# Static schedule constants for weight splitting, the recurrent thought chain and the final normalisation of a gated cross-attention and feed-forward kernel

A Trainium2 kernel in raw Bass, reviewed for correctness before it was run.

## The reference

~~~python
import numpy as np
import jax
import jax.numpy as jnp
def _softmax(x, axis=-1):
    return jax.nn.softmax(x, axis=axis)
def _gelu(x):
    return jax.nn.gelu(x, approximate=True)
def _silu(x):
    return jax.nn.silu(x)
def _sigmoid(x):
    return jax.nn.sigmoid(x)
def _layernorm(x, axis=-1, eps=1e-05):
    m = jnp.mean(x, axis=axis, keepdims=True)
    v = jnp.var(x, axis=axis, keepdims=True)
    return (x - m) / jnp.sqrt(v + eps)
def _scatter_add(tgt, idx, src, axis=0):
    return tgt.at[idx].add(src)
def _segment_sum(src, seg, n):
    return jax.ops.segment_sum(src, seg, n)
kernel_name = 'mk_flamingo_gated_d1_seqx_r8_376c1c'
def setup_inputs(seed: int=0):
    np.random.seed(seed)
    _w = jnp.asarray
    def _rec_inputs():
        import jax
        import jax.numpy as jnp
        _rk = jax.random.key(seed)
        x = -0.0002928 + 1 * jax.random.normal(jax.random.fold_in(_rk, 1), (4, 256, 256), jnp.float32)
        _lenS = 256 - jax.random.randint(jax.random.fold_in(_rk, 7), (4,), 0, max(1, 256 // 4) + 1, jnp.int32)
        _lenS2 = 256 - jax.random.randint(jax.random.fold_in(_rk, 8), (4,), 0, max(1, 256 // 4) + 1, jnp.int32)
        _ctx_512P = jax.random.normal(jax.random.fold_in(_rk, 11), (4, 16, 64), jnp.float32)
        _ctx_512c = jax.random.dirichlet(jax.random.fold_in(_rk, 511), 0.3 * jnp.ones((16,), jnp.float32), (4, 256))
        _ctx_512t = jnp.einsum('bsk,bkd->bsd', _ctx_512c, _ctx_512P)
        _ctx_512t = _ctx_512t * jax.lax.rsqrt(jnp.mean(jnp.square(_ctx_512t)) + 1e-12) * 0.953939
        ctx_512 = 0.000227908 + 0.99994 * (_ctx_512t + 0.3 * jax.random.normal(jax.random.fold_in(_rk, 611), (4, 256, 64), jnp.float32))
        _g = jax.random.normal(jax.random.fold_in(_rk, 9001), (2, 1), jnp.float32)
        _g = jnp.sign(_g) * jnp.maximum(jnp.abs(_g), 1.0) + (_g == 0) * 1.0
        g_xattn = _g[0]
        g_ffn = _g[1]
        return (x, ctx_512, g_xattn, g_ffn)
    x, ctx_512, g_xattn, g_ffn = _rec_inputs()
    def _L0_xattn_setup():
        import jax, jax.numpy as jnp
        import numpy as np
        B, S, L = (2, 128, 128)
        DIM_Q, H, K, D_C, D_CQ, R = (256, 16, 128, 64, 192, 64)
        def _rope_tables(seq_len, dim, dtype):
            inv_freq = 1.0 / 10000.0 ** (jnp.arange(0, dim, 2, dtype=dtype) / dim)
            t = jnp.arange(seq_len, dtype=dtype)
            freqs = t[:, None] * inv_freq[None, :]
            sin = jnp.repeat(jnp.sin(freqs), 2, axis=-1)
            cos = jnp.repeat(jnp.cos(freqs), 2, axis=-1)
            return (sin, cos)
        def _rotate_half(x):
            h = x.shape[-1] // 2
            return jnp.concatenate([-x[..., h:], x[..., :h]], axis=-1)
        key = jax.random.key(seed)
        ks = jax.random.split(key, 8)
        s_in = 1.0 / np.sqrt(DIM_Q)
        s_k = 1.0 / np.sqrt(K)
        s_cq = 1.0 / np.sqrt(D_CQ)
        s_c = 1.0 / np.sqrt(D_C)
        return {'hidden_q': jax.random.normal(ks[0], (B, S, DIM_Q), jnp.float32), 'kv_c': jax.random.normal(ks[1], (B, L, D_C), jnp.float32), 'Wq': jax.random.normal(ks[2], (H * K, DIM_Q), jnp.float32) * s_in, 'w_kc_q': jax.random.normal(ks[3], (H, K, D_CQ), jnp.float32) * s_k, 'w_kc_kv': jax.random.normal(ks[4], (H, K, D_C), jnp.float32) * s_k, 'W_qr': jax.random.normal(ks[5], (H, D_CQ, R), jnp.float32) * s_cq / np.sqrt(R), 'W_kr': jax.random.normal(ks[6], (H, D_C, R), jnp.float32) * s_c, 'Wo': jax.random.normal(ks[7], (DIM_Q, H * K), jnp.float32) * s_k}
    _L0_xattn_all = _L0_xattn_setup()
    _L0_xattn_in = {k: v for k, v in _L0_xattn_all.items() if k in ('Wq', 'w_kc_q', 'w_kc_kv', 'W_qr', 'W_kr', 'Wo')}
    del _L0_xattn_all
    def _L0_ffn_setup():
        import jax, jax.numpy as jnp
        import numpy as np
        EPS = 1e-06
        K_STEPS = 4
        USE_GATING = True
        def layer_norm(x, gamma, beta):
            mu = jnp.mean(x, axis=-1, keepdims=True)
            var = jnp.mean(jnp.square(x - mu), axis=-1, keepdims=True)
            return (x - mu) * jax.lax.rsqrt(var + EPS) * gamma + beta
        key = jax.random.key(seed)
        B, L, D, H = (4, 512, 256, 1024)
        ks = jax.random.split(key, 16)
        s = 0.02
        return {'x': jax.random.normal(ks[0], (B, L, D), dtype=jnp.float32), 'in_gamma': jnp.ones((D,), jnp.float32), 'in_beta': jnp.zeros((D,), jnp.float32), 'agg_w': jax.random.normal(ks[1], (D, D), jnp.float32) * s, 'agg_b': jnp.zeros((D,), jnp.float32), 'pn_gamma': jnp.ones((D,), jnp.float32), 'pn_beta': jnp.zeros((D,), jnp.float32), 'd1_w': jax.random.normal(ks[2], (D, H), jnp.float32) * s, 'd1_b': jnp.zeros((H,), jnp.float32), 'd2_w': jax.random.normal(ks[3], (H, D), jnp.float32) * s, 'd2_b': jnp.zeros((D,), jnp.float32), 'bc_w': jax.random.normal(ks[4], (D, D), jnp.float32) * s, 'bc_b': jnp.zeros((D,), jnp.float32), 'gate_w': jax.random.normal(ks[5], (D, D), jnp.float32) * s, 'gate_b': jnp.zeros((D,), jnp.float32), 'out_gamma': jnp.ones((D,), jnp.float32), 'out_beta': jnp.zeros((D,), jnp.float32)}
    _L0_ffn_all = _L0_ffn_setup()
    _L0_ffn_in = {k: v for k, v in _L0_ffn_all.items() if k in ('in_gamma', 'in_beta', 'agg_w', 'agg_b', 'pn_gamma', 'pn_beta', 'd1_w', 'd1_b', 'd2_w', 'd2_b', 'bc_w', 'bc_b', 'gate_w', 'gate_b', 'out_gamma', 'out_beta')}
    del _L0_ffn_all
    return {'x': x, 'ctx_512': ctx_512, 'g_xattn': g_xattn, 'g_ffn': g_ffn, 'L0_xattn_Wq': _L0_xattn_in['Wq'], 'L0_xattn_w_kc_q': _L0_xattn_in['w_kc_q'], 'L0_xattn_w_kc_kv': _L0_xattn_in['w_kc_kv'], 'L0_xattn_W_qr': _L0_xattn_in['W_qr'], 'L0_xattn_W_kr': _L0_xattn_in['W_kr'], 'L0_xattn_Wo': _L0_xattn_in['Wo'], 'L0_ffn_in_gamma': _L0_ffn_in['in_gamma'], 'L0_ffn_in_beta': _L0_ffn_in['in_beta'], 'L0_ffn_agg_w': _L0_ffn_in['agg_w'], 'L0_ffn_agg_b': _L0_ffn_in['agg_b'], 'L0_ffn_pn_gamma': _L0_ffn_in['pn_gamma'], 'L0_ffn_pn_beta': _L0_ffn_in['pn_beta'], 'L0_ffn_d1_w': _L0_ffn_in['d1_w'], 'L0_ffn_d1_b': _L0_ffn_in['d1_b'], 'L0_ffn_d2_w': _L0_ffn_in['d2_w'], 'L0_ffn_d2_b': _L0_ffn_in['d2_b'], 'L0_ffn_bc_w': _L0_ffn_in['bc_w'], 'L0_ffn_bc_b': _L0_ffn_in['bc_b'], 'L0_ffn_gate_w': _L0_ffn_in['gate_w'], 'L0_ffn_gate_b': _L0_ffn_in['gate_b'], 'L0_ffn_out_gamma': _L0_ffn_in['out_gamma'], 'L0_ffn_out_beta': _L0_ffn_in['out_beta']}
def reference(x, ctx_512, g_xattn, g_ffn, L0_xattn_Wq, L0_xattn_w_kc_q, L0_xattn_w_kc_kv, L0_xattn_W_qr, L0_xattn_W_kr, L0_xattn_Wo, L0_ffn_in_gamma, L0_ffn_in_beta, L0_ffn_agg_w, L0_ffn_agg_b, L0_ffn_pn_gamma, L0_ffn_pn_beta, L0_ffn_d1_w, L0_ffn_d1_b, L0_ffn_d2_w, L0_ffn_d2_b, L0_ffn_bc_w, L0_ffn_bc_b, L0_ffn_gate_w, L0_ffn_gate_b, L0_ffn_out_gamma, L0_ffn_out_beta):
    import jax
    import jax.numpy as jnp
    def _L0_xattn_ref(hidden_q, kv_c, Wq, w_kc_q, w_kc_kv, W_qr, W_kr, Wo):
        import jax, jax.numpy as jnp
        import numpy as np
        B, S, L = (2, 128, 128)
        DIM_Q, H, K, D_C, D_CQ, R = (256, 16, 128, 64, 192, 64)
        def _rope_tables(seq_len, dim, dtype):
            inv_freq = 1.0 / 10000.0 ** (jnp.arange(0, dim, 2, dtype=dtype) / dim)
            t = jnp.arange(seq_len, dtype=dtype)
            freqs = t[:, None] * inv_freq[None, :]
            sin = jnp.repeat(jnp.sin(freqs), 2, axis=-1)
            cos = jnp.repeat(jnp.cos(freqs), 2, axis=-1)
            return (sin, cos)
        def _rotate_half(x):
            h = x.shape[-1] // 2
            return jnp.concatenate([-x[..., h:], x[..., :h]], axis=-1)
        b, s, _ = hidden_q.shape
        l = kv_c.shape[1]
        q_hk = (hidden_q @ Wq.T).reshape(b, s, H, K)
        q_big = jnp.einsum('bshk,hkq->bshq', q_hk, w_kc_q)
        sin, cos = _rope_tables(l, D_C, kv_c.dtype)
        kv_rope = kv_c * cos[None] + _rotate_half(kv_c) * sin[None]
        q_r = jnp.einsum('bshq,hqr->bhsr', q_big, W_qr)
        k_r = jnp.einsum('bld,hdr->bhlr', kv_rope, W_kr)
        scores = jnp.einsum('bhsr,bhlr->bhsl', q_r, k_r)
        attn = jax.nn.softmax(scores, axis=-1)
        ctx_c = jnp.einsum('bhsl,bld->bhsd', attn, kv_rope)
        ctx_lat = jnp.einsum('bhsd,hkd->bshk', ctx_c, w_kc_kv)
        out = ctx_lat.reshape(b, s, H * K) @ Wo.T
        return out
    def _L0_ffn_ref(x, in_gamma, in_beta, agg_w, agg_b, pn_gamma, pn_beta, d1_w, d1_b, d2_w, d2_b, bc_w, bc_b, gate_w, gate_b, out_gamma, out_beta):
        import jax, jax.numpy as jnp
        import numpy as np
        EPS = 1e-06
        K_STEPS = 4
        USE_GATING = True
        def layer_norm(x, gamma, beta):
            mu = jnp.mean(x, axis=-1, keepdims=True)
            var = jnp.mean(jnp.square(x - mu), axis=-1, keepdims=True)
            return (x - mu) * jax.lax.rsqrt(var + EPS) * gamma + beta
        x_norm = layer_norm(x, in_gamma, in_beta)
        thought = x_norm[:, -1, :] @ agg_w + agg_b
        for _ in range(K_STEPS):
            t = layer_norm(thought, pn_gamma, pn_beta)
            t = jax.nn.gelu(t @ d1_w + d1_b, approximate=False)
            thought = thought + (t @ d2_w + d2_b)
        broadcast = (thought @ bc_w + bc_b)[:, None, :]
        if USE_GATING:
            gate = jax.nn.sigmoid(x @ gate_w + gate_b)
            out = x + gate * broadcast
        else:
            out = x + broadcast
        return layer_norm(out, out_gamma, out_beta)
    x = x + jnp.tanh(g_xattn[0]) * _L0_xattn_ref(_layernorm(x, axis=-1), ctx_512, L0_xattn_Wq, L0_xattn_w_kc_q, L0_xattn_w_kc_kv, L0_xattn_W_qr, L0_xattn_W_kr, L0_xattn_Wo)
    x = x + jnp.tanh(g_ffn[0]) * _L0_ffn_ref(_layernorm(x, axis=-1), L0_ffn_in_gamma, L0_ffn_in_beta, L0_ffn_agg_w, L0_ffn_agg_b, L0_ffn_pn_gamma, L0_ffn_pn_beta, L0_ffn_d1_w, L0_ffn_d1_b, L0_ffn_d2_w, L0_ffn_d2_b, L0_ffn_bc_w, L0_ffn_bc_b, L0_ffn_gate_w, L0_ffn_gate_b, L0_ffn_out_gamma, L0_ffn_out_beta)
    return x
_drawn_inputs = setup_inputs
def setup_inputs(seed=0):
    import zlib
    import numpy as np
    out = dict(_drawn_inputs(seed))
    spreads = {'L0_ffn_in_gamma': (1.0, 0.2),
     'L0_ffn_in_beta': (0.0, 0.516),
     'L0_ffn_agg_b': (0.0, 0.1),
     'L0_ffn_pn_gamma': (1.0, 0.2),
     'L0_ffn_pn_beta': (0.0, 0.469),
     'L0_ffn_d1_b': (0.0, 0.1),
     'L0_ffn_d2_b': (0.0, 0.1),
     'L0_ffn_bc_b': (0.0, 0.1),
     'L0_ffn_gate_b': (0.0, 0.658),
     'L0_ffn_out_gamma': (1.0, 0.2),
     'L0_ffn_out_beta': (0.0, 0.1)}
    factors = {}
    for name, (base, spread) in spreads.items():
        noise = np.random.default_rng([zlib.crc32(name.encode()), seed]).standard_normal(out[name].shape)
        drawn = base * np.exp(spread * noise) if base else spread * noise
        out[name] = jnp.asarray(drawn.astype(out[name].dtype))
    for name, factor in factors.items():
        out[name] = (out[name] * factor).astype(out[name].dtype)
    return out
~~~

## The kernel before

This version passed the check below.

Parts that the change does not touch are left out, as marked.

~~~python
from contextlib import ExitStack
import concourse.bass as bass
from concourse import mybir
F32 = mybir.dt.float32
F32R = mybir.dt.float32r
BF16 = mybir.dt.bfloat16
ALU = mybir.AluOpType
ACT = mybir.ActivationFunctionType
AX = mybir.AxisListType
P = 128
NB, S, D = 4, 256, 256
H, K, DC, DCQ, R = 16, 128, 64, 192, 64
HID = 1024
STEPS = 4
NU = NB * S // P
KB = D // P
LB = S // P
HG = 4
NG = H // HG
JQ = DCQ // 2
HB = HID // P
EPS_BLOCK, EPS_FFN = 1e-5, 1e-6
PROBS_BUFS = 3
OUT_BUFS = 3
Y_BUFS = 2
W_CHUNKS = 8
PARTS = 3
QB = P // NB
SLAB = (1, 0, 2, 3)
UNIT_START = (0.23, 3.95, 7.94, 11.93, 15.85, 19.98, 24.02, 27.94)
FOLD_A_START, FOLD_B_START = (0.36, 1.47, 1.99, 3.0), (-1.46, 0.47, 1.35, 3.28)
ONCE = {
    "kv_rope": -6.85, "g_tanh": 0.89, ("wkrT", 0): -3.4, ("wkrT", 1): -3.45, ("kvT", 0): -2.4, ("kvT", 1): -1.66,
    ("vecT", 0): 1.76,
}
FOLD_A = {
    ("wkcqT", 0): -4.13, ("wkcqT", 1): -3.73, "qrT": -3.2, "qk": -2.45, "foldAT": -1.91, "foldA": -1.55, "gq": 0.51,
}
FOLD_B = {
    ("woT", 0): 0.53, ("woT", 1): 0.8, "foldB": 3.2,
}
FIRST_PAIR = {
    "x_stats": -23.23, "x_norm": -2.53, "xT": -0.19,
}
PAIR = {
    "x_stats": -8.31, "x_norm": -6.76, "xT": -3.9, "gq": -3.26,
}
GQ_PITCH = 1.1
SMAX_FIRST_PAIR, SMAX = (2.1, 2.2), (1.56, 1.92)
Q_HI_LOAD, SHIFT_T = 5.16, 5.43
SCORE_LAG = 7.0
AFTER = {
    "st": 0.04, "pv": 1.37, ("ctxT", 0): 4.31, ("ctxT", 1): 5.15, "out": 5.95, "y_norm": 6.3, "yT": 6.66,
    "gate": 7.56,
}
AFTER_LAST = {
    "st": 0.41, "pv": 1.47, ("ctxT", 0): 3.08, ("ctxT", 1): 5.2, "out": 5.82, "y_norm": 6.65, "yT": 8.14,
    "gate": 10.77,
}
LAST_PITCH = 0.77
W_PARTS_START, W_PARTS_PITCH = 8.36, 1.01
THOUGHT_START = 26.04
THOUGHT_PITCH = (0.34, 0.38, 0.35, 0.35, 0.23, 0.31, 1.1, 0.34, 0.27, 0.31, 1.06, 0.44,
                 0.28, 0.08, 0.95, 0.01, 0.28, 0.01, 0.34, 0.91, 0.01, 0.01)
FINAL_LAG = (13.75, 21.86, 13.65, 5.68, 16.68, 12.96, 11.12, 16.13)
FINAL_PITCH, FINAL_NORM = 0.8, 1.13
MOVED = {
    ("ctxT", 0): -0.05, ("ctxT", 1): -0.02, ("ctxT", 3): -0.09, ("ctxT", 6): -0.02, ("f_norm", 0): 0.04,
    ("f_norm", 1): -0.14, ("f_norm", 3): -0.04, ("f_norm", 4): 0.33, ("f_norm", 7): 0.35, ("f_pre", 1): 0.13,
    ("f_pre", 3): 0.16, ("f_pre", 6): -0.17, ("f_pre", 7): -0.16, ("foldA", 1): 0.03, ("foldA", 2): 0.52,
    ("foldA", 3): 0.29, ("foldAT", 1): -0.16, ("foldAT", 2): -0.54, ("foldAT", 3): -0.0, ("gate", 1): 0.33,
    ("gate", 2): 1.07, ("gate", 4): -0.17, ("gate", 5): 0.03, ("gate", 7): -1.09, ("gq", 1): 0.21, ("gq", 2): 0.04,
    ("gq", 3): -0.08, ("kvT", 0): 0.31, ("out", 0): -0.51, ("out", 4): -0.12, ("pv", 0): -0.08, ("pv", 1): 0.02,
    ("pv", 2): 0.03, ("pv", 3): -0.01, ("q_hi_load", 1): 0.23, ("q_hi_load", 2): -0.47, ("q_hi_load", 3): 0.14,
    ("q_hi_load", 5): -0.13, ("q_hi_load", 6): -0.4, ("q_hi_load", 7): -1.06, ("qk", 0): 0.1, ("qk", 1): -0.01,
    ("qk", 2): -0.14, ("qk", 3): 0.35, ("qrT", 0): 0.34, ("qrT", 3): 0.15, ("shiftT", 0): 0.09, ("shiftT", 3): 0.02,
    ("shiftT", 6): 0.01, ("shiftT", 7): 0.04, ("smax", 2): 0.32, ("smax", 6): -0.05, ("st", 0): 0.02,
    ("st", 1): -0.05, ("st", 2): -0.57, ("st", 3): 0.11, ("st", 5): 0.63, ("st", 7): 0.01, ("vecT", 0): 0.07,
    ("w_parts", 0): 0.09, ("w_parts", 1): -0.02, ("wkcqT", 0): 0.1, ("wkcqT", 1): -0.03, ("wkcqT", 2): 0.0,
    ("wkrT", 0): -0.01, ("wkrT", 1): 0.11, ("woT", 0): -0.14, ("woT", 1): -0.29, ("woT", 3): -0.05,
    ("woT", 6): 0.14, ("xT", 0): -0.27, ("xT", 1): -0.08, ("xT", 3): 0.05, ("x_norm", 2): -0.02,
    ("x_norm", 5): 0.34, ("x_norm", 6): -0.28, ("x_norm", 7): -0.03, ("x_stats", 0): -1.05, ("x_stats", 1): 0.0,
    ("x_stats", 2): -0.07, ("x_stats", 5): 0.06, ("x_stats", 7): 0.13, ("yT", 0): 0.27, ("yT", 1): 0.03,
    ("yT", 3): -0.04, ("yT", 5): 0.74, ("yT", 6): 0.28, ("y_norm", 1): 0.01, ("y_norm", 2): 0.01,
    ("y_norm", 3): -0.08, ("y_norm", 4): 0.15, ("y_norm", 6): -0.21, ("y_stats", 0): 0.13, ("y_stats", 1): 0.1,
}
def mixed(u):
    return u < NU // 2
def x_tile(u):
    return SLAB[u] if mixed(u) else u
def first_row(u):
    if not mixed(u):
        return 0
    return S - 2 * QB * (1 + u // 2) + QB * (SLAB[u] % 2)
def kv_batch(u, g):
    return g if mixed(u) else u - NU // 2
def smax_order(u):
    return (0, 2, 4, 6, 1, 3, 5, 7) if mixed(u) else (0, 2, 1, 3, 4, 6, 5, 7)
def thought_pieces():
    pieces = [[("c_stats", 0)], [("c_norm", 0), ("thoughtT", 0)], [("agg", 0), ("c_stats", 1)]]
    for k in range(STEPS):
        pieces += [[("c_norm", k + 1), ("thoughtT", k + 1)], [("up", k)], [("down", k)]]
        pieces += [[("downT", k)] + ([("c_stats", k + 2)] if k + 1 < STEPS else [])]
    return pieces + [[("thoughtT", STEPS + 1)], [("bc", 0)], [("bc_rows", 0), ("bc_rows", 1), ("bc_rows", 2)]]
def make_plan():
    at = []
    def put(tick, *entry):
        at.append((tick + MOVED.get(entry[:2], 0), len(at), entry))
    for i in range(2):
        put(ONCE["wkrT", i], "wkrT", i)
    put(ONCE["kv_rope"], "kv_rope")
    put(ONCE["g_tanh"], "g_tanh")
    for i in range(2):
        put(ONCE["kvT", i], "kvT", i)
    put(ONCE["vecT", 0], "vecT", 0)
    for g in range(NG):
        for i in range(2):
            put(FOLD_A_START[g] + FOLD_A["wkcqT", i], "wkcqT", g, i)
        for name in ("qrT", "qk", "foldAT", "foldA"):
            put(FOLD_A_START[g] + FOLD_A[name], name, g)
        for i in range(2):
            put(FOLD_B_START[g] + FOLD_B["woT", i], "woT", 2 * g + i)
        put(FOLD_B_START[g] + FOLD_B["foldB"], "foldB", g)
    for U in range(NU // 2):
        start, pair = (UNIT_START[2 * U], PAIR) if U else (0, FIRST_PAIR)
        for u in (2 * U, 2 * U + 1):
            put(start + pair["x_stats"], "x_stats", u)
            put(start + pair["x_norm"], "x_norm", u)
        put(start + pair["xT"], "xT", U)
        for g in range(NG):
            put(start + g * GQ_PITCH + PAIR["gq"] if U else FOLD_A_START[g] + FOLD_A["gq"], "gq", U, g)
    for u in range(NU):
        for g in range(NG):
            for i in range(2):
                put(UNIT_START[u] + g + (SMAX if u > 1 else SMAX_FIRST_PAIR)[i], "smax", u, smax_order(u)[2 * g + i])
        put(UNIT_START[u] + Q_HI_LOAD, "q_hi_load", u)
        put(UNIT_START[u] + SHIFT_T, "shiftT", u)
        start = UNIT_START[u] + SCORE_LAG
        after, pitch = (AFTER_LAST, LAST_PITCH) if u == NU - 1 else (AFTER, 1)
        for g in range(NG):
            put(start + g * pitch, "st", u, g, 0)
            put(start + g * pitch + after["st"], "st", u, g, 1)
            put(start + g * pitch + after["pv"], "pv", u, g)
        for i in range(2):
            put(start + after["ctxT", i], "ctxT", u, i)
        put(start + after["out"], "out", u)
        put(start + after["out"], "y_stats", u)
        for name in ("y_norm", "yT", "gate"):
            put(start + after[name], name, u)
    for i in range(2 * W_CHUNKS):
        put(W_PARTS_START + W_PARTS_PITCH * i, "w_parts", i // W_CHUNKS, i % W_CHUNKS)
    tick = THOUGHT_START
    for n, piece in enumerate(thought_pieces()):
        for entry in piece:
            put(tick, *entry)
        tick += THOUGHT_PITCH[n]
    for u in range(NU):
        tick = max(tick + FINAL_PITCH, UNIT_START[u] + SCORE_LAG + FINAL_LAG[u])
        put(tick, "f_pre", u)
        put(tick + FINAL_NORM, "f_norm", u)
    return [entry for _, _, entry in sorted(at)]
RINGS = {
    "max_ring": ("wkrT", "qk", "foldAT", "smax"),
    "score_ring": ("wkcqT", "woT", "st"),
    "ctx_ring": ("qrT", "foldB", "pv"),
    "misc_ring": ("kvT", "xT", "vecT", "foldA", "gq", "shiftT", "ctxT", "out", "yT", "gate", "thoughtT", "agg",
                  "up", "down", "downT", "bc", "bc_rows"),
}
SPLIT = ("kvT", "xT", "foldA", "foldB", "gq", "ctxT")
STATS = ("x_stats", "y_stats", "c_stats", "f_pre")
def gated_cross_attention_ffn(nc, t, out):
    plan = make_plan()
    place, turn = {}, {}
    for r, (ring, stages) in enumerate(RINGS.items()):
        for n, entry in enumerate(e for e in plan if e[0] in stages):
            place[entry], turn[entry] = 2 * r + n % 2, n // 2
    def nth(stages):
        return {e: n + 1 for n, e in enumerate(e for e in plan if e[0] in stages)}
    split_n = nth(SPLIT)
    stats_n = nth(STATS)
    x_norm_n, y_norm_n, c_norm_n = nth(("x_norm",)), nth(("y_norm",)), nth(("c_norm",))
    f_norm_n = nth(("f_norm",))
    job = {e: n - 1 for e, n in stats_n.items()}
    jobs = len(job)
    with ExitStack() as ctx:
        def sb(name, shape, dt=F32, stack=ctx):
            return stack.enter_context(nc.sbuf_tensor(name, shape, dt))
        def sem(name):
            return ctx.enter_context(nc.semaphore(name))
        ps = ctx.enter_context(nc.psum_tensor("ps", [P, 8, 512], F32))
        consts = sb("consts", [P, P + 2 * LB * DC])
        ident = consts[:, 0:P]
        rope_cos = consts[:, P:P + LB * DC].rearrange("p (l d) -> p l d", l=LB)
        rope_sin = consts[:, P + LB * DC:P + 2 * LB * DC].rearrange("p (l d) -> p l d", l=LB)
        kv1 = sb("kv1", [P, NB, LB, DC + 1])
        kv_hi2 = sb("kv_hi2", [P, NB, S], F32R)
        kv_lo = sb("kv_lo", [P, NB, S], F32R)
        x = sb("x", [P, NU, D])
        xn = sb("xn", [P, 2, D])
        y = sb("y", [P, Y_BUFS, D])
        xT_hi = sb("xT_hi", [P, KB, 2 * P], F32R)
        xT_lo = sb("xT_lo", [P, KB, 2 * P], F32R)
        A_hi = sb("A_hi", [P, KB, H * DC], F32R)
        A_lo = sb("A_lo", [P, KB, H * DC], F32R)
        B_hi = sb("B_hi", [P, H // 2, D], F32R)
        B_lo = sb("B_lo", [P, H // 2, D], F32R)
        agg_w = sb("agg_w", [P, KB, D])
        bc_w = sb("bc_w", [P, KB, D])
        gate_w = sb("gate_w", [P, KB, D])
        vec_rows = sb("vec_rows", [16, P])
        vecs = sb("vecs", [P, 16])
        agg_b = sb("agg_b", [NB, D])
        d2_b = sb("d2_b", [NB, D])
        bc_b = sb("bc_b", [NB, D])
        gate_b = sb("gate_b", [P, D])
        out_gamma = sb("out_gamma", [P, D])
        out_beta = sb("out_beta", [P, D])
        g_raw = sb("g_raw", [P, 2])
        g_tanh = sb("g_tanh", [P, 2])
        bn6 = sb("bn6", [P, 2, 6])
        mean_var = sb("mean_var", [P, jobs, 2])
        var_eps = sb("var_eps", [P, jobs])
        rstd = sb("rstd", [P, jobs])
        minus_half = sb("minus_half", [P, 1])
        row_max = sb("row_max", [P, 2, H])
        shift = sb("shift", [H, 2, P], F32R)
        prob_sum_inv = sb("prob_sum_inv", [P, HG])
        yT = sb("yT", [P, KB, P])
        last_rows = sb("last_rows", [NB, D])
        thought = sb("thought", [NB, D])
        thought_bias = sb("thought_bias", [NB, D])
        thought_norm = sb("thought_norm", [NB, D])
        thoughtT = sb("thoughtT", [P, KB, NB])
        thoughtT_rest = sb("thoughtT_rest", [P, KB, NB])
        thoughtT_parts = sb("thoughtT_parts", [P, KB, PARTS * NB], BF16)
        hid_sum = sb("hid_sum", [P, HB, NB])
        hid_in = sb("hid_in", [P, HB, NB])
        hid = sb("hid", [P, HB, NB])
        hid_rest = sb("hid_rest", [P, HB, NB])
        hid_parts = sb("hid_parts", [P, HB, PARTS * NB], BF16)
        down_sumT = sb("down_sumT", [P, KB, NB])
        bc4 = sb("bc4", [NB, D])
        q_split = [sb("q_split0", [P, 2 * H * P], F32R)]
        q_hi = sb("q_hi", [P, 2, H * P], F32R)
        stage = ExitStack()
        ctxt = sb("ctxt", [P, NB, LB, DC], F32, stage)
        rope_t = sb("rope_t", [P, LB, DC], F32, stage)
        wkr = sb("wkr", [P, H // 2, R], F32, stage)
        wkrT = sb("wkrT", [R, H * DC], F32, stage)
        wqr = sb("wqr", [JQ, H, 2, R], F32, stage)
        wkcq = sb("wkcq", [P, H, DCQ], F32, stage)
        wkcqT = sb("wkcqT", [JQ, 2, HG, 2, P], F32, stage)
        qrT = sb("qrT", [R, 2, HG * P], F32, stage)
        qk = sb("qk", [P, 2, HG * DC], F32, stage)
        AT = sb("AT", [P, 2, HG // 2, D], F32, stage)
        wq = sb("wq", [P, H, D], F32, stage)
        wo = sb("wo", [P, KB, H * K], F32, stage)
        wkckv = sb("wkckv", [P, H, DC], F32, stage)
        woT = sb("woT", [P, 4, 2, D], F32, stage)
        stage.close()
        q_split.append(sb("q_split1", [P, 2 * H * P], F32R))
        probs = sb("probs", [P, PROBS_BUFS, LB, HG * P])
        ctxn = sb("ctxn", [P, H * DC])
        ctxT_hi = sb("ctxT_hi", [P, H // 2, P], F32R)
        ctxT_lo = sb("ctxT_lo", [P, H // 2, P], F32R)
# ... lines 266 to 771 left out
        def _(pe):
# ... lines 773 to 776 left out
            for e in plan:
# ... lines 778 to 787 left out
                if name == "xT":
                    U = e[1]
# ... lines 790 to 902 left out
                if name == "st":
                    _, u, g, lb = e
                    U = u // 2
# ... lines 906 to 1026 left out
_INS = ["x", "ctx_512", "g_xattn", "g_ffn", "L0_xattn_Wq", "L0_xattn_w_kc_q", "L0_xattn_w_kc_kv", "L0_xattn_W_qr",
# ... lines 1028 to 1044 left out
def kernel(**inputs):
# ... lines 1046 to 1051 left out
    for name, a in {**given, **shape_constants()}.items():
        arrays[f"in_{name}"] = a
        aps[name] = nc.dram_tensor(f"in_{name}", a.shape, mybir.dt.from_np(a.dtype), kind="ExternalInput").ap()
    out = nc.dram_tensor("out_x", (NB, S, D), F32, kind="ExternalOutput").ap()
# ... lines 1056 to 1059 left out
~~~

## The change

The thought chain needs only the last row of each batch, and all four of those rows lie in unit 0. The new constants therefore start the chain just after unit 0's gate instead of at 26.04, so that its serial latency hides under the attention of units 1 to 6. The bf16 splitting of the FFN weights is started earlier and packed tighter, so that it is finished before the first `up`. The chain's pitches are stretched because it now shares the engines, and the final stages of the early units move forward to use the earlier broadcast.

~~~diff
--- before.py
+++ after.py
@@ -57,13 +57,12 @@
     "st": 0.41, "pv": 1.47, ("ctxT", 0): 3.08, ("ctxT", 1): 5.2, "out": 5.82, "y_norm": 6.65, "yT": 8.14,
     "gate": 10.77,
 }
 LAST_PITCH = 0.77
-W_PARTS_START, W_PARTS_PITCH = 8.36, 1.01
-THOUGHT_START = 26.04
-THOUGHT_PITCH = (0.34, 0.38, 0.35, 0.35, 0.23, 0.31, 1.1, 0.34, 0.27, 0.31, 1.06, 0.44,
-                 0.28, 0.08, 0.95, 0.01, 0.28, 0.01, 0.34, 0.91, 0.01, 0.01)
-FINAL_LAG = (13.75, 21.86, 13.65, 5.68, 16.68, 12.96, 11.12, 16.13)
+W_PARTS_START, W_PARTS_PITCH = 7.6, 0.58
+THOUGHT_START = 15.0
+THOUGHT_PITCH = (0.51, 0.57, 0.52, 0.52, 0.35, 0.46, 1.65, 0.51, 0.41, 0.46, 1.59, 0.66, 0.42, 0.3, 1.42, 0.3, 0.42, 0.3, 0.51, 1.36, 0.3, 0.3)
+FINAL_LAG = (24.3, 22.05, 19.6, 17.1, 15.0, 12.96, 11.12, 16.13)
 FINAL_PITCH, FINAL_NORM = 0.8, 1.13
 MOVED = {
     ("ctxT", 0): -0.05, ("ctxT", 1): -0.02, ("ctxT", 3): -0.09, ("ctxT", 6): -0.02, ("f_norm", 0): 0.04,
     ("f_norm", 1): -0.14, ("f_norm", 3): -0.04, ("f_norm", 4): 0.33, ("f_norm", 7): 0.35, ("f_pre", 1): 0.13,
~~~

## The check

The check is the build for the chip, then a run in the instruction-level simulator with its race detector on. The run must end, and the outputs must be finite and agree with the reference within bounds. The ways it can end:

A. it passes
B. a data race: two accesses to the same memory (SBUF, PSUM or DRAM) that nothing orders, a PSUM bank conflict among them
C. a semaphore race: a wait that different increments can meet, or an increment or clear that is not ordered with a wait and can change what the wait sees
D. deadlock or hang: instructions wait on each other for ever, whether the build finds the cycle, the simulator stops, or the run times out
E. NaN or inf turns up in an output or on the way
F. wrong values: finite, but they differ from the reference by more than the check allows
G. a read of memory that was never written or still holds another tile's data, or an access out of bounds
H. the build refuses the kernel: no space, an operand or instruction that the hardware rules do not allow, or a check of the builder such as low-precision accumulation
I. the chip stops the program with an error

## The review, before the run

Only tick constants change, so tensors, shapes, dtypes and the arithmetic inside each stage stay as they were. What can break is the order in `make_plan()` and any wait that silently relied on the old order. The stage bodies are mostly not visible. The plan has therefore been recomputed and checked against the visible dependencies.

**Start of the chain.** `first_row(0)` is 256-64+32 = 224, so unit 0 holds rows 224..255 of all four batches. Its `y_norm` is at 0.23+7+6.3 = 13.53 and its `gate` at 14.79. `c_stats 0` is at 15.0, after both.

**Split weights before use.** `w_parts` now runs from 7.69 to 7.6+15·0.58-0.02 = 16.28. `up 0` falls at 17.12 and `down 0` at 17.47, so all sixteen pieces precede them.

**Reuse of the staging memory.** The last `foldB` is at 3.28+3.2 = 6.48 and the last `woT` pair near 4.1, both ahead of the first `w_parts` at 7.69. Unit 1's `smax` entries at 7.05 and 7.15 and unit 0's first `st` at 7.25 also remain ahead of it. An order inherited through those PE results should survive.

**Shape of the chain.** `thought_pieces()` yields 3+16+3 = 22 pieces, and the new `THOUGHT_PITCH` has 22 values, all positive. Pieces keep their order. Pairs such as `downT`/`c_stats` share a tick and are tie-broken by insertion index. `bc` is at 28.24 and `bc_rows` at 28.54.

**Final stages.** `f_pre` lands near 31.53, 33.13, 34.54, 36.19, 37.85, 39.94, 41.97 and 50.91. Each follows `bc_rows` and its own gate: gate 4 at 30.24, gate 5 at 34.57, gate 6 at 38.58, gate 7 at 44.62. Every `f_norm` follows its `f_pre`. `q_hi_load 7` at 32.04 still precedes `f_norm 0` at 32.70, so output stores are not pulled ahead of pending q loads.

**PSUM.** Ring parity changes for `misc_ring`, but `place[entry], turn[entry] = 2 * r + n % 2, n // 2` is derived from the plan. Reuse of a bank therefore follows the new order if the waits use these tables. The other three rings contain no moved stages. The Trainium skill's PSUM page says engines must be kept apart per bank and quadrant, and the ring handover is the mechanism here.

**Deferred evacuation.** Two misc entries placed between a fill and a later evacuation could deadlock a two-bank ring. If `y_stats` were what evacuates the bank of `out`, the widest gap would be `out 0` at 12.67 to `y_stats 0` at 13.31, and no moved stage falls inside it. For unit 4 the gap is 28.68 to 28.80, and all `bc_rows` precede it.

**Statistics.** `stats_n` and `job` come from the plan. `mean_var`, `var_eps` and `rstd` have one column per job. `bn6` has only two slots, but its stats and aggregate steps alternate in job order whichever stage owns the job.

**Semaphore counts.** `split_n` covers no moved stage. The norm counts are separate for x, y, c and f, and each family keeps its own order.

**Uninitialised reads and numerics.** `up` follows all splits, `f_pre` follows the broadcast, and no accumulation order changes. The build allocates the same memory, since `jobs` is unchanged.

The least trusted place is the new overlap of the thought chain with `x_stats`/`x_norm` 6 and 7, `xT 3` and `gq 3` (15.7 to 24.0). The old chain started after all of them. A hidden wait that assumed the x path was finished, or a hard-coded bank parity, would show here as a race or a deadlock. The visible counters are all plan-derived, and every visible dependency still points backwards in the plan.

A 0.79, B 0.07, C 0.03, D 0.06, E 0.01, F 0.01, G 0.02, H 0.01, I 0.00

Forecast: A

## The result

The version passed the check.

## An earlier try

An earlier version of this change deadlocked:

~~~text
DeadlockException: Deadlock detected!
simulate(): machine quiescent with 57 timeline(s) still parked — deadlock:
  core 0 I-1187: parked on SemWait { wait: SyncWait { sync_type: semaphore, id: 107, ant_name: Some("full7"), wait_mode: sem_ge_imm, wait_value: Some(19), wait_reg: None }, receive_overhead_ns: 7 }
  core 0 I-1189: parked on DeviceAcquire { device: Engine { engine: DVE, component: WAIT_STAGE }, role: OTHER, parts: DeviceParts { mask: 65535, mode: 0 } }
  core 0 I-1191: parked on DeviceAcquire { device: Engine { engine: DVE, component: WAIT_STAGE }, role: OTHER, parts: DeviceParts { mask: 65535, mode: 0 } }
  core 0 I-1193: parked on DeviceAcquire { device: Engine { engine: DVE, component: WAIT_STAGE }, role: OTHER, parts: DeviceParts { mask: 65535, mode: 0 } }
  core 0 I-134: parked on SemWait { wait: SyncWait { sync_type: semaphore, id: 114, ant_name: Some("free6"), wait_mode: sem_ge_imm, wait_value: Some(20), wait_reg: None }, receive_overhead_ns: 0 }
  core 0 I-2762: parked on DeviceAcquire { device: Engine { engine: PE, component: WAIT_STAGE }, role: OTHER, parts: DeviceParts { mask: 65535, mode: 0 } }
[cut]
~~~

From that version to this one:

~~~diff
--- before.py
+++ after.py
@@ -52,20 +52,20 @@
 AFTER = {
     "st": 0.04, "pv": 1.37, ("ctxT", 0): 4.31, ("ctxT", 1): 5.15, "out": 5.95, "y_norm": 6.3, "yT": 6.66,
     "gate": 7.56,
 }
 AFTER_LAST = {
     "st": 0.41, "pv": 1.47, ("ctxT", 0): 3.08, ("ctxT", 1): 5.2, "out": 5.82, "y_norm": 6.65, "yT": 8.14,
     "gate": 10.77,
 }
 LAST_PITCH = 0.77
-W_PARTS_START, W_PARTS_PITCH = 8.36, 1.01
-THOUGHT_START = 14.6
+W_PARTS_START, W_PARTS_PITCH = 7.6, 0.58
+THOUGHT_START = 15.0
 THOUGHT_PITCH = (0.51, 0.57, 0.52, 0.52, 0.35, 0.46, 1.65, 0.51, 0.41, 0.46, 1.59, 0.66, 0.42, 0.3, 1.42, 0.3, 0.42, 0.3, 0.51, 1.36, 0.3, 0.3)
 FINAL_LAG = (24.3, 22.05, 19.6, 17.1, 15.0, 12.96, 11.12, 16.13)
 FINAL_PITCH, FINAL_NORM = 0.8, 1.13
 MOVED = {
     ("ctxT", 0): -0.05, ("ctxT", 1): -0.02, ("ctxT", 3): -0.09, ("ctxT", 6): -0.02, ("f_norm", 0): 0.04,
     ("f_norm", 1): -0.14, ("f_norm", 3): -0.04, ("f_norm", 4): 0.33, ("f_norm", 7): 0.35, ("f_pre", 1): 0.13,
     ("f_pre", 3): 0.16, ("f_pre", 6): -0.17, ("f_pre", 7): -0.16, ("foldA", 1): 0.03, ("foldA", 2): 0.52,
     ("foldA", 3): 0.29, ("foldAT", 1): -0.16, ("foldAT", 2): -0.54, ("foldAT", 3): -0.0, ("gate", 1): 0.33,
     ("gate", 2): 1.07, ("gate", 4): -0.17, ("gate", 5): 0.03, ("gate", 7): -1.09, ("gq", 1): 0.21, ("gq", 2): 0.04,
~~~

## Why

The change edits tick constants only, so its risk lies in the order that `make_plan()` produces. The earlier try points to the order that matters.

**The earlier try.** It had the same `THOUGHT_PITCH`, `THOUGHT_START = 14.6` and the old `W_PARTS_START, W_PARTS_PITCH = 8.36, 1.01`. With `MOVED`, set 0 of `w_parts` ran from 8.45 to 15.52. Set 1 ran from 16.42 to 23.49, with its second piece at 17.43. The chain put `up 0` at 16.72 and `down 0` at 17.07. All of set 0 preceded `up 0`, but only one of the eight set 1 pieces preceded `down 0`.

`misc_ring` is ring 3, so `2 * r + n % 2` gives banks 6 and 7. In that plan 37 misc entries precede `down 0`: 2 `kvT`, 4 `foldA`, 3 `xT`, 1 `vecT`, 12 `gq`, 3 `shiftT`, 4 `ctxT`, 2 `out`, 1 `yT`, 1 `gate`, 2 `thoughtT`, `agg 0` and `up 0`. So `down 0` has n = 37, bank 7, turn 18, and is the nineteenth fill of that bank.

The tool shows I-1187 parked on `full7` with `wait_value: Some(19)`, with instructions behind it parked on the DVE wait stage. The next misc entry, `shiftT 3`, is the twentieth on bank 6. That fits I-134, parked on `free6` at 20, if that instruction wants `shiftT 3` evacuated.

In plan order PE reaches `down 0` first, and seven set 1 pieces stand after it. The reading is that `down 0` on PE needed those pieces. On that reading, the engine that makes them was held, itself or through another engine, by the evacuation of `down 0`, which precedes them in plan order. The engines then waited for each other in a cycle. A wait for the fill of `down 0` suggests that `up 0` was already through, so starting the chain before `gate 0` (14.6 against 14.79) is not what stopped it.

**This version.** Set 0 ends at 11.75 and set 1 at 16.28. `up 0` is at 17.12 and `down 0` at 17.47. All sixteen pieces precede both, with 1.19 ticks to spare before `down 0`. By count, moving `THOUGHT_START` to 15.0 alone would have left six pieces behind `down 0`. The two edits were not run separately.

**PSUM and counters.** The early chain reshuffles the parity of `misc_ring`. `place`, `turn`, `stats_n`, `job` and the norm counters are all computed from the same plan, so they follow. A bank number or count fixed for the old order could have broken here, and the passing run with its race detector shows no sign of one.

**Final stages.** `bc_rows` is at 28.54 and the first `f_pre` at 31.53. Each later `f_pre` also follows its own `gate`, so the same kind of inversion does not arise there.

**Not settled.** The bodies of `w_parts` and `down`, their engines and their waits are left out. The convention that `full` counts turn + 1 is inferred from the match of 19 and 20. PE's own blocking wait is not in the printed part of the message. How little margin would still pass was not run.

## On a chip

A simulator pass does not show that the bank handovers in the new order hold under a chip's real timing: the Trainium skill's PSUM page says that two engines on one bank and quadrant at once raise an error and may return wrong data, with no arbitration. The table-driven ring order is in the code, but the waits that enforce it are in lines left out, and no chip run is shown.

## The review in hindsight

The forecast was right. The deciding step was "`up 0` falls at 17.12 and `down 0` at 17.47, so all sixteen pieces precede them". The earlier try failed this same comparison: it left seven pieces behind `down 0`.

The review's ranking was less good. It called the overlap with `x_stats`/`x_norm` 6 and 7, `xT 3` and `gq 3` the least trusted place. The shown deadlock stopped at `down 0`, and the visible constants put the last split piece 1.19 ticks ahead of `down 0`, against 1.47 from `y_norm 0` to `c_stats 0`.

There is a small slip. For the span from `out 0` at 12.67 to `y_stats 0` at 13.31 the review says "no moved stage falls inside it". A `w_parts` piece now lands there, at 7.6+9·0.58-0.02 = 12.80. It is in no PSUM ring, so the argument about two misc entries still stands.

## What to carry to other kernels

When a static schedule moves a consumer chain earlier, recompute the tick of the last producer piece, offsets included, and compare it with the first consumer of each weight set separately. In the earlier try, by plan order, the first set stood ahead of `up 0` and seven of the second set's eight pieces stood behind `down 0`, and the run deadlocked. When such a run parks on a bank semaphore, count the ring entries up to the waited value: the number can name the stage that never ran.
